# A change to a kernel

A Trainium2 kernel in raw Bass. Each change is traced through the code before it is run; then its result is given, and at the end why.

## The inputs

From the reference program:

~~~python
kernel_name = 'mk_flamingo_gated_d2_seqx_r8_3cb2fe'
~~~

The reference program's inputs, by name, type and shape:

~~~text
x: float32 [4, 256, 256]
ctx_2048: float32 [4, 256, 256]
mask_BxS2_if1: int32 [4, 256]
g_xattn: float32 [2]
g_ffn: float32 [2]
L0_xattn_Wh: float32 [2, 128, 128]
L0_xattn_wg_w: float32 [256, 256]
L0_xattn_wo_w: float32 [256, 256]
L0_xattn_gn_gamma: float32 [256]
L0_xattn_gn_beta: float32 [256]
L0_ffn_router_w: float32 [8, 256]
L0_ffn_gate_w: float32 [8, 176, 256]
L0_ffn_up_w: float32 [8, 176, 256]
L0_ffn_down_w: float32 [8, 256, 176]
L1_xattn_w_q: float32 [256, 256]
L1_xattn_w_k: float32 [64, 256]
L1_xattn_w_v: float32 [64, 256]
L1_xattn_w_o: float32 [256, 256]
L1_xattn_b_o: float32 [256]
L1_ffn_w_gate: float32 [256, 1024]
L1_ffn_w_up: float32 [256, 1024]
L1_ffn_w_down: float32 [1024, 256]
~~~

## The kernel

This version passes the check below. Parts that the changes do not touch are left out, as marked.

~~~python
import numpy as np
import concourse.bass as bass
from concourse import mybir
from contextlib import ExitStack
P = 128
BATCH, SEQ, DIM = 4, 256, 256
TOKENS = BATCH * SEQ
TILES = TOKENS // P
KT = DIM // P
UNIT = 512
UNITS = TOKENS // UNIT
UNIT_TILES = UNIT // P
RET_HEADS, RET_HD = 2, 128
EXPERTS, EXPERT_I = 8, 176
SLOTS = TILES + EXPERTS - 1
SORTED_LOADS = (0, 2, 7)
EXPERT_R = EXPERT_I - P
HEADS, GROUPS, HD = 32, 8, 8
PER_GROUP = HEADS // GROUPS
QUADS = 4
HALVES = GROUPS // QUADS
# ... lines 22 to 30 stand in the diff
def build_program(nc, a, out):
    F32, F32R, BF16, I32 = mybir.dt.float32, mybir.dt.float32r, mybir.dt.bfloat16, mybir.dt.int32
    ALU = mybir.AluOpType
    ACT = mybir.ActivationFunctionType
    AX = mybir.AxisListType.X
    ctx = ExitStack()
    with ctx:
        def sb(name, shape, dt=F32):
            return ctx.enter_context(nc.sbuf_tensor(name, shape, dt))
        sems = {}
        def sem(name):
            if name not in sems:
                sems[name] = ctx.enter_context(nc.semaphore(name))
            return sems[name]
        x_sb = sb("x_sb", [P, TILES, DIM])
# ... lines 46 to 63 left out
        small_c = sb("small_c", [P, 103])
        tri = sb("tri", [P, 2, P], BF16)
        tg = sb("tg", [P, 4])
        bo_t = beta
# ... lines 68 to 70 left out
        padselr = sb("padselr", [1, P], F32R)
        padrow = sb("padrow", [1, TOKENS], F32R)
# ... lines 73 to 86 left out
        r_slot = sb("r_slot", [P, SLOTS, EXPERTS])
        slot_f = sb("slot_f", [P, SLOTS])
        slot_expert = sb("slot_expert", [P, SLOTS], I32)
# ... lines 90 to 95 left out
        vaug = sb("vaug", [P, TILES, GROUPS, 32])
        mx = sb("mx", [P, 2, 2, QUADS, HALVES, PER_GROUP])
        nmx = sb("nmx", [P, 2, 2, 2 * HEADS], F32R)
        nmT = sb("nmT", [2 * HEADS, 2, SEQ], F32R)
        rden = sb("rden", [P, 2, HALVES, QUADS])
# ... lines 101 to 103 left out
        sorted_x = region[:, 0, 0:SLOTS * DIM].rearrange("p (s n) -> p s n", s=SLOTS)
        sorted_y = region[:, 1, 0:SLOTS * DIM].rearrange("p (s n) -> p s n", s=SLOTS)
        own_y = region[:, 0, 3840:5888].rearrange("p (k n) -> p k n", k=TILES)
        xn1 = region[:, 1, 4096:6144].rearrange("p (k n) -> p k n", k=TILES)
        pt0 = [region[:, u, 0:4096].rearrange("p (j h n) -> p j h n", j=QUADS, h=PER_GROUP) for u in range(2)]
        pt1 = [region[:, u, 4096:6144].rearrange("p (j h n) -> p j h n", j=QUADS, h=PER_GROUP) for u in range(2)]
# ... lines 110 to 117 left out
        mask_row = sT[0:1, :, :, :].rearrange("p s t n -> p (s t n)").bitcast(I32)
        amat = sb("amat", [P, RET_HEADS, 4 * P])
        aneg = silu[:, :, 0:3 * P]
        qhi = sb("qhi", [P, 2, HALVES, SEQ], F32R)
# ... lines 122 to 128 stand in the diff
            wh = brief("wh", [P, RET_HEADS, RET_HD])
            decay = brief("decay", [P, RET_HEADS, 3 * P])
            wg = brief("wg", [P, KT, DIM])
            wo0 = brief("wo0", [P, KT, DIM])
            e_down2 = brief("e_down2", [EXPERT_R, EXPERTS, DIM])
        kblk_all = sb("kblk", [P, 2, HALVES, QUADS, SEQ], F32R)
        kblk = [[kblk_all[:, s, q, :, :] for q in range(HALVES)] for s in range(2)]
# ... lines 136 to 139 left out
        x_sorted = nc.dram_tensor("x_sorted", (SLOTS * P, DIM), F32, kind="Internal").ap()
        y_sorted = nc.dram_tensor("y_sorted", (SLOTS * P, DIM), F32, kind="Internal").ap()
        banks = [ctx.enter_context(nc.psum_tensor(f"bank{i}", [P, UNIT], F32)) for i in range(8)]
        KINDS = {"main": (0, 1, 2, 3), "turn": (4, 5), "tok": (6, 7),
                 "max": (0, 1, 2), "exp": (3, 4, 5), "wide": (0, 1, 2, 3, 4, 5),
                 "turn1": (6,), "tok1": (7,), "last": (6, 7)}
        fills, occupant, turns = {}, {}, {}
        def acquire(pe, stage, i, kind):
            n = turns.get(kind, 0)
            turns[kind] = n + 1
            bank = KINDS[kind][n % len(KINDS[kind])]
            if bank in occupant:
                before, m = occupant[bank]
                pe.wait_ge(sem(before + "_taken"), m + 1)
            occupant[bank] = (stage, i)
            fills[stage, i] = banks[bank][:, :]
            return fills[stage, i]
        def filled(eng, stage, i):
            eng.wait_ge(sem(stage + "_ready"), i + 1)
            return fills[stage, i]
        def ready(ins, stage):
            ins.then_inc(sem(stage + "_ready"), 1)
        def taken(ins, stage):
            ins.then_inc(sem(stage + "_taken"), 1)
        def score_fill(n):
            q, c = divmod(n, 12)
            return (q, c, 0, slice(0, 4)) if c < 4 else (q, (c - 4) // 2, 1, slice(c % 2 * 2, c % 2 * 2 + 2))
        def weight_fill(n):
            q, c = divmod(n, 12)
            return (q, c // 2, 0, slice(c % 2 * 2, c % 2 * 2 + 2)) if c < 8 else (q, c - 8, 1, slice(0, 4))
        def tile_cols(k):
            return slice(k * P, (k + 1) * P)
# ... lines 172 to 179 left out
        def _(pe):
            def mm(dst, lhsT, rhs, first, last):
                return pe.matmul(dst, lhsT, rhs, start=first, stop=last)
# ... lines 183 to 271 left out
            dst = acquire(pe, "rank", 0, "main")[:, 0:(TILES + 1) * EXPERTS].rearrange("p (k e) -> p k e", e=EXPERTS)
            pe.matmul(dst[:, 0:TILES, :], tri[:, 0, :], onehot16[:, :, :], start=True, stop=False, skip_group_check=True)
            for k in range(TILES):
                later = TILES - k
                ins = pe.matmul(dst[:, k + 1:TILES + 1, :], tri[:, 1, :],
                                onehot16[:, k, :].unsqueeze(1).to_broadcast([P, later, EXPERTS]),
                                start=False, stop=(k == TILES - 1), skip_group_check=True)
            ready(ins, "rank")
            def queries(b, n):
# ... lines 281 to 284 left out
                seq = slice(b * SEQ, (b + 1) * SEQ)
                dst = acquire(pe, "qp", b, "tok1")
                pe.wait_ge(sem("ln2_taken"), 2 * b + 2)
                for q in range(HALVES):
                    for t in range(KT):
                        ins = mm(dst[:, q * SEQ:(q + 1) * SEQ], wq[:, t, tile_cols(q)], xT[:, t, seq], t == 0, t == KT - 1)
                ready(ins, "qp")
            def query_stack(b, one):
                s = b % 2
                pe.wait_ge(sem("qp_taken"), b + 1)
                for q in range(HALVES):
                    for h in range(2):
                        dst = acquire(pe, "qs", 4 * b + 2 * q + h, one)
                        for e in range(2):
                            hg = 2 * h + e
                            mm(dst[:, e * SEQ:(e + 1) * SEQ], selr[:, hg * P:(hg + 1) * P], qhi[:, s, q, :], True, False)
                            ins = mm(dst[:, e * SEQ:(e + 1) * SEQ], selr[:, (4 + hg) * P:(5 + hg) * P], qlo[:, s, q, :], False, True)
                        ready(ins, "qs")
            def keys(b, one):
                s = b % 2
                seq = slice(b * SEQ, (b + 1) * SEQ)
                dst = acquire(pe, "kp", b, one)
                if b == 0:
                    loaded(pe, "w1", 4)
                for t in range(KT):
                    ins = mm(dst[:, 0:SEQ], wk[:, t, :], ctxT[:, t, seq], t == 0, t == KT - 1)
                ready(ins, "kp")
                dst = acquire(pe, "vp", b, one)
                for r in range(2):
                    for t in range(KT):
                        w = GROUPS * HD
                        ins = mm(dst[:, r * w:(r + 1) * w], ctxT[:, t, tile_cols(2 * b + r)], wv[:, t, :], t == 0, t == KT - 1)
                ready(ins, "vp")
                if b == 0:
                    pe.wait_ge(sem("sel_made"), 2)
# ... lines 320 to 333 stand in the diff
                dst = acquire(pe, "sa", 24 * b + n, "max").rearrange("p (j m) -> p j m", m=(nt + 1) * P)
                pe.matmul(dst, qst[:, s, q, hg, tile_cols(nt)], kblk[s][q][:, quads, 0:(nt + 1) * P],
                          start=True, stop=False, skip_group_check=True)
                diagonal = dst[:, :, nt * P:(nt + 1) * P]
                ready(pe.matmul(diagonal, identb[:, :], causb[:, 0:diagonal.shape[1], :], start=False, stop=True,
                                skip_group_check=True), "sa")
            def neg_turn(b, kind):
                s = b % 2
                for nt in range(2):
                    dst = acquire(pe, "nmT", 2 * b + nt, kind)
                    pe.wait_ge(sem("nm_made"), 2 * b + nt + 1)
                    ready(pe.transpose(dst[0:2 * HEADS, 0:P], nmx[:, s, nt, :].bitcast(F32), ident[:, :]), "nmT")
            def weights(b, n):
                s = b % 2
                q, j, mt, heads = weight_fill(n)
                if n == 0:
# ... lines 350 to 367 stand in the diff
                if c < PER_GROUP:
                    f = 4 * i + c
                    dst = acquire(pe, "avT", f, "turn1")
                    if c == 0:
                        pe.wait_ge(sem("av_taken"), 4 * b + 2 + nt + 1)
                    for q in range(HALVES):
                        ins = pe.transpose(dst[:, tile_cols(q)], avT[nt][:, q, c * P:(c + 1) * P], ident[:, :])
                    ready(ins, "avT")
                elif c == PER_GROUP:
                    pe.wait_ge(sem("avT_taken"), 4 * i + 4)
                    turn_pair("atT", i, att[:, i % 2, :], "turn1")
                else:
                    dst = acquire(pe, "res2", i, "tok1")[:, 0:DIM]
                    pe.wait_ge(sem("atT_taken"), i + 1)
                    for t in range(KT):
# ... lines 383 to 389 stand in the diff
                turn_pair("sx", i, sorted_x[:, i, :], "turn")
            def slot_gate_up(i):
                expert = pe.value_load(slot_expert[0:1, i:i + 1], min_val=0, max_val=EXPERTS - 1)
                dst = acquire(pe, "sg", i, "main")[:, 0:2 * EXPERT_I]
                pe.wait_ge(sem("sx_taken"), i + 1)
                for t in range(KT):
                    ins = mm(dst, sT[:, i % 2, t, :], e_gu[:, t, bass.ds(expert, 1), :].rearrange("p e n -> p (e n)"),
                             t == 0, t == KT - 1)
                ready(ins, "sg")
                return expert
            def slot_act_turn(i):
                dst = acquire(pe, "sa_t", i, "turn")
                pe.wait_ge(sem("sg_taken"), i + 1)
                pe.transpose(dst[:, 0:P], sact[:, i % 2, 0:P], ident[:, :])
                ready(pe.transpose(dst[0:EXPERT_R, P:2 * P], sact[:, i % 2, P:EXPERT_I], ident[:, :]), "sa_t")
            def slot_down(i, expert):
                dst = acquire(pe, "sy", i, "tok")[:, 0:DIM]
                pe.wait_ge(sem("sa_t_taken"), i + 1)
                one = bass.ds(expert, 1)
                mm(dst, sT[:, 2 + i % 2, 0, :], e_down[:, one, :].rearrange("p e n -> p (e n)"), True, False)
                ready(mm(dst, sT[0:EXPERT_R, 2 + i % 2, 1, :], e_down2[:, one, :].rearrange("p e n -> p (e n)"), False, True), "sy")
# ... lines 411 to 415 left out
            for i in range(SLOTS + 1):
                if i + 2 < SLOTS:
                    slot_turn(i + 2)
                if i + 1 < SLOTS:
                    expert.append(slot_gate_up(i + 1))
                if i >= 1:
# ... lines 422 to 427 stand in the diff
            for n in range(24):
                scores(0, n)
# ... lines 430 to 452 stand in the diff
                c = j * 2 * P + blk * P
                for stage, w in (("fg", f_gate), ("fu", f_up)):
                    dst = acquire(pe, stage, 4 * g + j, "wide")
                    for t in range(KT):
                        ins = mm(dst, w[:, t, c:c + P], xT[:, t, us], t == 0, t == KT - 1)
                    ready(ins, stage)
            def down(k, kind, tiles):
                u, c = k // UNIT_TILES, (k % UNIT_TILES) * P
                dst = (acquire(pe, "res3", k, kind) if tiles.start == 0 else fills["res3", k])[:, 0:DIM]
                for m in tiles:
                    ins = mm(dst, hs[u][:, m, c:c + P], f_down[:, m, :], m == 0, m == FFN_MT - 1)
                if tiles.stop == FFN_MT:
                    ready(ins, "res3")
# ... lines 466 to 469 left out
            for n in range(8):
                gate_up(n // 4, n % 4)
                for c in range(2 * n, min(2 * n + 2, 12)):
                    finish(BATCH - 1, c)
# ... lines 474 to 484 left out
            for k in range(UNIT_TILES, TILES):
                down(k, "wide", range(4))
            pe.wait_ge(sem("hs_made"), 16)
            for k in range(UNIT_TILES, TILES):
                down(k, "wide", range(4, FFN_MT))
        @block.sync
        def _(sp):
            for k in range(0, TILES, 2):
                load(sp, f"x{k}", x_sb[:, k:k + 2, :], a["x"][k:k + 2].rearrange("k p n -> p k n"))
                if k == 0:
                    load(sp, "wh", wh[:, :, :], a["wh"])
                    for u in range(UNITS):
                        us = slice(u * UNIT, (u + 1) * UNIT)
# ... lines 498 to 515 left out
            sp.dma_start(x_sorted.rearrange("(s p) n -> p s n", p=P),
                         zero[:, :].unsqueeze(1).to_broadcast([P, SLOTS, DIM])).then_inc(sem("sorted_zeroed"), 16)
# ... lines 518 to 528 left out
            for n, first in enumerate(SORTED_LOADS):
                end = (SORTED_LOADS + (SLOTS,))[n + 1]
# ... lines 531 to 533 left out
            for i in range(SLOTS):
# ... lines 535 to 539 left out
            for b in range(BATCH):
                sp.wait_ge(sem("nmT_taken"), 2 * b + 2)
                for piece in range(2):
                    rows = slice(piece * HEADS, (piece + 1) * HEADS)
                    dst = qst[24 + piece:P:32, b % 2, :, :, :]
                    sp.dma_start(dst.rearrange("p q h n -> p (q h) n").bitcast(F32),
                                 nmT[rows, b % 2, :].bitcast(F32))\
                      .then_inc(sem("max_rows"), 16)
            for k in range(TILES):
                sp.wait_ge(sem("res3_taken"), k + 1)
                sp.dma_start(out[k], x_sb[:, k, :]).then_inc(sem("stored"), 16)
            sp.wait_ge(sem("stored"), 16 * TILES)
        @block.gpsimd
        def _(pool):
            pool.memset(zero[:, :], 0.0).then_inc(sem("zero_set"), 1)
            pool.memset(power[:, :], -0.5).then_inc(sem("power_set"), 1)
            pool.memset(vaug[:, :, :, :], 1.0).then_inc(sem("ones_set"), 1)
# ... lines 557 to 559 left out
            def inverse_std(layer, k, eps):
                pool.wait_ge(sem(f"mv{layer}"), k + 1)
                pool.tensor_scalar(veps[:, layer, k:k + 1], mv[:, layer, k, 1:2], eps, None, ALU.add)\
                    .then_inc(sem("veps"), 1)
                chain[0] += 1
                pool.wait_ge(sem("veps"), chain[0])
                pool.tensor_tensor(out=rstd[:, layer, k:k + 1], in0=veps[:, layer, k:k + 1],
                                   in1=power[:, :], op=ALU.pow).then_inc(sem(f"rstd{layer}"), 1)
            for k in range(TILES):
                inverse_std(0, k, LN_EPS)
            for k in range(TILES + 4):
                if k < TILES:
# ... lines 572 to 603 stand in the diff
                                        bass.IndirectOffsetOnAxis(ap=place[:, k:k + 1], axis=0))\
                    .then_inc(sem(f"y_back{k // 2}"), 16)
                if k == 1:
                    pool.wait_ge(sem("y_back0"), 32)
                    for t in range(2):
# ... lines 609 to 620 stand in the diff
                        js = slice(n % 2 * 2, n % 2 * 2 + 2)
                        pool.wait_ge(sem("sb_taken"), 24 * b + 12 * q + (4, 8, 10, 12)[n])
                        block = pt0[q][:, js, :, 0:P] if n < 2 else pt1[q][:, js, :, :]
                        pool.affine_select(out=block, in_=block, compare_op=ALU.is_ge, fill=0.0, base=0,
# ... lines 625 to 632 stand in the diff
            for k in (TILES - 2, TILES - 1):
                inverse_std(3, k, LN_EPS)
        @block.scalar
        def _(act):
            def ln_turn(layer, k):
                src = filled(act, f"ln{layer}", k)
                taken(act.activation(xT[:, :, tile_cols(k)], src[:, 0:DIM].rearrange("p (t n) -> p t n", t=KT), ACT.Copy),
                      f"ln{layer}")
            for i in range(4):
                u, h = divmod(i, RET_HEADS)
                taken(act.activation(kT0[:, h, u * UNIT:(u + 1) * UNIT], filled(act, "rk", i), ACT.Copy), "rk")
            for k in range(TILES):
                ln_turn(0, k)
            for i in range(4):
                h, u = divmod(i, UNITS)
                taken(act.activation(qT0[:, h, u * UNIT:(u + 1) * UNIT], filled(act, "rq", i), ACT.Copy), "rq")
            loaded(act, "gates", 2)
            act.activation(tg[:, :], gates[:, :], ACT.Tanh).then_inc(sem("tanh"), 1)
            for k in range(TILES):
                b, t = divmod(k, 2)
                src = filled(act, "rv", k)[:, 0:256].rearrange("p (h n) -> p h n", h=2)
                taken(act.activation(v0[:, t, :, b * P:(b + 1) * P], src, ACT.Copy), "rv")
            for i in range(4):
                st, h = divmod(i, 2)
                dst = o_sb[:, st:TILES:2, h * P:(h + 1) * P]
                taken(act.activation(dst, filled(act, "ro", i).rearrange("p (b e) -> p b e", b=BATCH), ACT.Copy), "ro")
            loaded(act, "sel", 3)
            act.activation(selr[:, :], sel_in[:, 0:10 * P], ACT.Copy).then_inc(sem("sel_made"), 1)
            act.activation(padselr[:, :], sel_in[0:1, 10 * P:11 * P], ACT.Copy).then_inc(sem("sel_made"), 1)
            for k in range(TILES + 3):
                if k < TILES:
                    src = filled(act, "wyT", k)
                    if k >= 2:
                        act.wait_ge(sem("res0_ready"), k - 1)
                    taken(act.activation(actT[:, k % 2, :, :], src[:, 0:DIM].rearrange("p (t n) -> p t n", t=KT),
                                         ACT.Copy), "wyT")
                if k >= 3:
                    ln_turn(1, k - 3)
            act.wait_ge(sem("vdiff"), 1)
            act.activation(r_s[:, 3, :], r_s[:, 2, :], ACT.Exp).then_inc(sem("vexp"), 1)
            def keys(b):
                s = b % 2
                src = filled(act, "kp", b)
                if b >= 2:
                    act.wait_ge(sem("ks_ready"), 2 * b - 2)
                act.activation(khl[:, s, :], src[:, 0:SEQ], ACT.Copy).then_inc(sem("k_high"), 1)
                src = filled(act, "vp", b)[:, 0:2 * GROUPS * HD].rearrange("p (k g d) -> p k g d", k=2, g=GROUPS)
                if b == 0:
                    act.wait_ge(sem("ones_set"), 1)
# ... lines 682 to 692 stand in the diff
                if n != QUERIES_AT + 4:
                    return
                s = b % 2
                src = filled(act, "qp", b).rearrange("p (q n) -> p q n", q=HALVES)
# ... lines 697 to 699 left out
            def query_stack(b):
                s = b % 2
                for q in range(HALVES):
                    for h in range(2):
                        src = filled(act, "qs", 4 * b + 2 * q + h).rearrange("p (h n) -> p h n", h=2)
                        if b >= 2:
                            act.wait_ge(sem("sb_ready"), 24 * (b - 1))
# ... lines 707 to 713 stand in the diff
                    act.wait_ge(sem("sg_ready"), i - 1)
                taken(act.activation(sT[:, i % 2, :, :], src, ACT.Copy), "sx")
            def slot_silu(i):
                src = filled(act, "sg", i)[:, 0:EXPERT_I]
# ... lines 718 to 724 left out
            for i in range(SLOTS):
                if i + 2 < SLOTS:
                    slot_turn(i + 2)
                if i + 1 < SLOTS:
                    slot_silu(i + 1)
                src = filled(act, "sa_t", i)
                if i >= 2:
                    act.wait_ge(sem("sy_ready"), i - 1)
                act.activation(sT[:, 2 + i % 2, 0, :], src[:, 0:P], ACT.Copy)
                taken(act.activation(sT[0:EXPERT_R, 2 + i % 2, 1, :], src[0:EXPERT_R, P:2 * P], ACT.Copy), "sa_t")
            def neg_turn(b):
                if b >= 2:
                    act.wait_ge(sem("max_rows"), 16 * 2 * (b - 1))
                for nt in range(2):
                    src = filled(act, "nmT", 2 * b + nt)[0:2 * HEADS, 0:P]
                    taken(act.activation(nmT[:, b % 2, tile_cols(nt)], src, ACT.Copy), "nmT")
            def exponentials(b, n):
                q, j, mt, heads = weight_fill(n)
                src = filled(act, "sb", 24 * b + n)
# ... lines 744 to 751 stand in the diff
                                     bias=padcol[:, key:key + 1], scale=float(HD) ** -0.5), "sb")
            def value_turn(b):
                for q in range(HALVES):
                    for nt in range(2):
                        src = filled(act, "av", 4 * b + 2 * q + nt)
                        if b >= 1:
                            act.wait_ge(sem("avT_ready"), 8 * (b - 1) + 4 * nt + 4)
                        taken(act.activation(avT[nt][:, q, :], src, ACT.Copy), "av")
            def finish(b, n):
                nt, c = divmod(n, 6)
                i = 2 * b + nt
                if c == PER_GROUP:
                    src = filled(act, "atT", i)[:, 0:DIM]
# ... lines 765 to 770 stand in the diff
            for n in range(24):
                queries(1, n)
# ... lines 773 to 780 stand in the diff
                        finish(b - 1, n // 2)
                    if b + 2 < BATCH:
                        queries(b + 2, n)
                    if n == NEGATE_AT and b + 1 < BATCH:
# ... lines 785 to 790 stand in the diff
                act.wait_ge(sem("fu_taken"), i + 1)
                if g >= 2 and j == 0:
                    act.wait_ge(sem("compared"), 3 * (g - 1))
                u, blk = divmod(g, FFN_BLOCKS)
# ... lines 795 to 797 left out
            for i in range(4 * FFN_BLOCKS * UNITS):
# ... lines 799 to 801 left out
                src = filled(act, "fg", i)
                if i >= 2:
                    act.wait_ge(sem("fu_taken"), i - 1)
                taken(act.activation(silu[:, i % 2, :], src, ACT.Silu), "fg")
                for c in range(2 * i, min(2 * i + 2, 12)):
                    finish(BATCH - 1, c)
# ... lines 808 to 811 left out
        def _(dve):
# ... lines 813 to 818 left out
            def norm(layer, k):
# ... lines 820 to 825 left out
                dve.tensor_scalar(dst, x_sb[:, k, :], mv[:, layer, k, 0:1], rstd[:, layer, k:k + 1],
                                  ALU.subtract, ALU.mult).then_inc(sem(f"xn{layer}"), 1)
            for k in range(TILES + 2):
                if k < TILES:
                    if k % 2 == 0:
                        loaded(dve, f"x{k}")
                    stat(0, k, x_sb[:, k, :])
# ... lines 833 to 836 left out
            for h in range(RET_HEADS):
                src = filled(dve, "rs", h)[:, 0:3 * P]
                taken(dve.tensor_tensor(out=aneg[:, h, :], in0=src, in1=decay[:, h, :], op=ALU.mult), "rs")
                dve.wait_ge(sem("rs_taken"), h + 1)
# ... lines 841 to 861 left out
            def gn_scale(k):
                dve.wait_ge(sem("rstd4"), k + 1)
                dve.wait_ge(sem("gn_z"), k + 1)
                dve.scalar_tensor_tensor(out=o_sb[:, k, :], in0=o_sb[:, k, :], scalar=rstd[:, 4, k:k + 1], in1=beta[:, :],
                                         op0=ALU.mult, op1=ALU.add).then_inc(sem("gn_y"), 1)
# ... lines 867 to 902 left out
            for u in range(UNITS):
                src = filled(dve, "log", u)[:, 0:UNIT_TILES * EXPERTS].rearrange("p (k e) -> p k e", e=EXPERTS)
                taken(dve.tensor_copy(logit[:, UNIT_TILES * u:UNIT_TILES * (u + 1), :], src), "log")
# ... lines 906 to 908 left out
            step(dve.tensor_tensor(out=r_b[:, :, :], in0=r_a[:, :, :], in1=each(small_c[:, 8:16], TILES, 1), op=ALU.mult))
# ... lines 910 to 913 left out
            step(dve.scalar_tensor_tensor(out=r_a[:, :, :], in0=onehot[:, :, :], scalar=DEAD,
                                          in1=logit[:, :, :], op0=ALU.mult, op1=ALU.add))
# ... lines 916 to 918 left out
            rank = filled(dve, "rank", 0)[:, 0:(TILES + 1) * EXPERTS].rearrange("p (k e) -> p k e", e=EXPERTS)
            step(dve.tensor_copy(r_s[:, 6, :], rank[:, TILES, :]))
            step(dve.tensor_tensor(out=r_b[:, :, :], in0=each(r_s[:, 6, :], TILES), in1=each(small_c[:, 16:24], EXPERTS, 1),
                                   op=ALU.is_gt))
            step(dve.reduce_sum(r_s[:, 7, :], r_b[:, :, :], AX))
            step(dve.tensor_tensor(out=r_a[:, :, :], in0=each(r_s[:, 7, :], EXPERTS, 1),
                                   in1=small_c[:, 24:88].rearrange("p (e f) -> p e f", e=EXPERTS), op=ALU.mult))
            step(dve.reduce_sum(r_s[:, 8, :], r_a[:, :, :], AX))
            taken(dve.tensor_tensor(out=r_b[:, :, :], in0=rank[:, 0:TILES, :], in1=each(r_s[:, 8, :], TILES, 1),
                                    op=ALU.add), "rank")
# ... lines 929 to 932 left out
            step(dve.scalar_tensor_tensor(out=r_s[:, 10, :], in0=r_s[:, 7, :], scalar=float(P), in1=r_s[:, 8, :],
                                          op0=ALU.mult, op1=ALU.add))
            step(dve.tensor_tensor(out=r_slot[:, :, :], in0=each(r_s[:, 10, :], SLOTS, 1),
                                   in1=each(small_c[:, 88:88 + SLOTS], EXPERTS), op=ALU.is_le))
# ... lines 937 to 940 left out
            step(dve.tensor_scalar(r_s[:, 4, :], r_s[:, 3, :], 1.0, None, ALU.add))
            step(dve.reciprocal(r_s[:, 5, :], r_s[:, 4, :]))
            step(dve.tensor_scalar(r_s[:, 11, :], r_s[:, 5, :], tg[:, 2:3], None, ALU.mult))
            def key_low(b):
                s = b % 2
                dve.wait_ge(sem("k_high"), b + 1)
# ... lines 947 to 954 stand in the diff
                if i >= 2:
                    dve.wait_ge(sem("sa_t_ready"), i - 1)
                taken(dve.tensor_tensor(out=sact[:, i % 2, :], in0=src, in1=silu[:, i % 2, 0:EXPERT_I], op=ALU.mult), "sg")
            slot_product(0)
            for i in range(SLOTS + 1):
                if i + 1 < SLOTS:
                    slot_product(i + 1)
                if i >= 1:
                    taken(dve.tensor_copy(sorted_y[:, i - 1, :], filled(dve, "sy", i - 1)[:, 0:DIM]), "sy")
            def expert_residual(k):
                dve.wait_ge(sem(f"y_back{k // 2}"), 32)
                dve.scalar_tensor_tensor(out=x_sb[:, k, :], in0=own_y[:, k, :], scalar=r_s[:, 11, k:k + 1],
                                         in1=x_sb[:, k, :], op0=ALU.mult, op1=ALU.add).then_inc(sem("x2"), 1)
                dve.wait_ge(sem("x2"), k + 1)
                stat(2, k, x_sb[:, k, :])
            def low_parts(b):
                s = b % 2
                dve.wait_ge(sem("q_high"), b + 1)
                src = filled(dve, "qp", b).rearrange("p (q n) -> p q n", q=HALVES)
                if b >= 2:
                    dve.wait_ge(sem("qs_ready"), 4 * b - 4)
                taken(dve.tensor_tensor(out=qlo[:, s, :, :], in0=src, in1=qhi[:, s, :, :].bitcast(F32),
                                        op=ALU.subtract), "qp")
            def row_maxima(b, n):
                q, hg, nt, quads = score_fill(n)
                src = filled(dve, "sa", 24 * b + n).rearrange("p (j m) -> p j m", m=(nt + 1) * P)
                taken(dve.reduce_max(mx[:, b % 2, nt, quads, q, hg], src, AX), "sa")
            def negate(b):
# ... lines 983 to 986 left out
                for nt in range(2):
                    m = mx[:, s, nt, :, :, :].rearrange("p j q h -> p (j q h)")
                    dve.tensor_scalar(nmx[:, s, nt, 0:HEADS], m, -1.0, None, ALU.mult).then_inc(sem("nm_high"), 1)
                    dve.wait_ge(sem("nm_high"), 2 * b + nt + 1)
                    dve.scalar_tensor_tensor(out=nmx[:, s, nt, HEADS:2 * HEADS], in0=m, scalar=-1.0,
                                             in1=nmx[:, s, nt, 0:HEADS].bitcast(F32), op0=ALU.mult,
                                             op1=ALU.subtract).then_inc(sem("nm_made"), 1)
            def finish(b, n):
                nt, c = divmod(n, 6)
                i = 2 * b + nt
                if c == 0 and i >= 2:
                    dve.wait_ge(sem("atT_ready"), i - 1)
                if c < PER_GROUP:
                    o = att[:, i % 2, :].rearrange("p (q j h d) -> p h q j d", q=HALVES, j=QUADS, h=PER_GROUP)
                    f = 4 * i + c
                    src = filled(dve, "avT", f)[:, 0:2 * P].rearrange("p (q j r) -> p q j r", q=HALVES, j=QUADS)
                    dve.reciprocal(rden[:, f % 2, :, :], src[:, :, :, HD]).then_inc(sem("rden_made"), 1)
                    dve.wait_ge(sem("rden_made"), f + 1)
                    taken(dve.tensor_tensor(out=o[:, c, :, :, :], in0=src[:, :, :, 0:HD],
# ... lines 1006 to 1025 stand in the diff
                queries(0, n)
            for n in range(24):
                row_maxima(0, n)
                if n % 4 == 3:
                    expert_residual(n // 4 + 2)
# ... lines 1031 to 1047 stand in the diff
                if step == 0:
                    dve.wait_ge(sem("abs_made"), 4 * g + 4)
                    if g >= 1:
                        dve.wait_ge(sem("hs_made"), 4 * g)
                    dve.tensor_tensor(out=cmp1[:, :, :], in0=m[:, 0:3, :], in1=m[:, 1:4, :], op=ALU.is_ge)\
# ... lines 1053 to 1057 left out
                elif step == 1:
                    dve.wait_ge(sem("compared"), 3 * g + 3)
                    dve.tensor_tensor(out=wins[:, 0:2, :], in0=cmp1[:, 0:2, :], in1=cmp2[:, :, :], op=ALU.add)\
# ... lines 1061 to 1063 left out
                    dve.tensor_tensor(out=wins[:, 3, :], in0=cmp1[:, 2, :], in1=cmp2[:, 1, :], op=ALU.add)\
                       .then_inc(sem("wins"), 1)
                    dve.wait_ge(sem("wins"), 7 * g + 3)
                    dve.tensor_tensor(out=wins[:, 0, :], in0=wins[:, 0, :], in1=cmp3[:, :], op=ALU.add)\
# ... lines 1068 to 1072 left out
                    dve.tensor_tensor(out=wins[:, 3, :], in0=wins[:, 3, :], in1=cmp3[:, :], op=ALU.add)\
# ... lines 1074 to 1084 left out
            for g in range(FFN_BLOCKS * UNITS):
# ... lines 1086 to 1088 left out
                for j in range(4):
                    i = 4 * g + j
                    u, blk = divmod(g, FFN_BLOCKS)
                    src = filled(dve, "fu", i)
                    dve.wait_ge(sem("fg_taken"), i + 1)
                    taken(dve.tensor_tensor(out=hs[u][:, 4 * blk + j, :], in0=src, in1=silu[:, i % 2, :], op=ALU.mult), "fu")
# ... lines 1095 to 1189 left out
~~~

## The check

Each version is built for the chip and then run in the instruction-level simulator with its race detector on. The run must end, and the outputs must be finite and agree with the reference within bounds. A version can fail by a data race, a semaphore race, a deadlock, NaN or inf, wrong values, a read of memory that it has not written, or a refusal by the build. The simulator fills memory that was never written with NaN and refuses most reads of bytes that still belong to an earlier tile.

## Change 1, to the kernel above

~~~diff
--- before.py
+++ after.py
@@ -22,9 +22,9 @@
 FFN_I = 1024
 FFN_MT = FFN_I // P
 FFN_BLOCKS = FFN_I // 4 // P
-LEAD = 6
+LEAD = 12
 QUERIES_AT = 10
-NEGATE_AT = 21
+NEGATE_AT = 15
 LN_EPS, GN_EPS = 1e-5, 1e-3
 MASKED = -float(2.0 ** 100)
 DEAD = -3.0e38
@@ -122,7 +122,6 @@
         qlo = sb("qlo", [P, 2, HALVES, SEQ], F32R)
         khl = sb("khl", [P, 2, SEQ], F32R)
         qst = sb("qst", [P, 2, HALVES, PER_GROUP, SEQ], F32R)
-        kst = sb("kst", [P, 2, HALVES, SEQ], F32R)
         with ExitStack() as early:
             def brief(name, shape):
                 return early.enter_context(nc.sbuf_tensor(name, shape, F32))
@@ -320,14 +319,15 @@
                     pe.wait_ge(sem("padrow_made"), 1)
                 pe.wait_ge(sem("kp_taken"), b + 1)
                 for q in range(HALVES):
-                    dst = acquire(pe, "ks", 2 * b + q, one)
+                    dst = acquire(pe, f"ks{q}", b, one)
                     mm(dst[:, 0:SEQ], selr[:, (8 + q) * P:(9 + q) * P], khl[:, s, :], True, False)
-                    ready(mm(dst[:, 0:SEQ], padselr[:, :], padrow[:, seq], False, True), "ks")
+                    ready(mm(dst[:, 0:SEQ], padselr[:, :], padrow[:, seq], False, True), f"ks{q}")
             def scores(b, n):
                 s = b % 2
                 q, hg, nt, quads = score_fill(n)
                 if n == 0:
-                    pe.wait_ge(sem("blocks_made"), 2 * QUADS * (b + 1))
+                    pe.wait_ge(sem("ks0_taken"), b + 1)
+                    pe.wait_ge(sem("ks1_taken"), b + 1)
                     pe.wait_ge(sem("qs_taken"), 4 * b + 4)
                     if b == 0:
                         loaded(pe, "caus", 2)
@@ -350,18 +350,18 @@
                     pe.wait_ge(sem("max_rows"), 16 * 2 * (b + 1))
                 dst = acquire(pe, "sb", 24 * b + n, "exp")
                 ready(mm(dst, kblk[s][q][:, j, tile_cols(mt)], qst[:, s, q, heads, mt * P:SEQ], True, True), "sb")
-            def values(b):
-                for q in range(HALVES):
+            def values(b, i):
+                q, nt = divmod(i, 2)
+                if nt == 0:
                     pe.wait_ge(sem("causal_done"), 8 * b + 4 * q + 4)
-                    for nt in range(2):
-                        dst = acquire(pe, "av", 4 * b + 2 * q + nt, "wide")
-                        pe.wait_ge(sem("vp_taken"), b + 1)
-                        for mt in range(nt + 1):
-                            for j in range(QUADS):
-                                rhs = pt0[q][:, j, :, tile_cols(nt)] if mt == 0 else pt1[q][:, j, :, :]
-                                ins = pe.matmul(dst[32 * j:32 * j + 32, :], vaug[:, 2 * b + mt, 4 * q + j, :], rhs,
-                                                start=(mt == 0), stop=(mt == nt), skip_group_check=True)
-                        ready(ins, "av")
+                dst = acquire(pe, "av", 4 * b + i, "wide")
+                pe.wait_ge(sem("vp_taken"), b + 1)
+                for mt in range(nt + 1):
+                    for j in range(QUADS):
+                        rhs = pt0[q][:, j, :, tile_cols(nt)] if mt == 0 else pt1[q][:, j, :, :]
+                        ins = pe.matmul(dst[32 * j:32 * j + 32, :], vaug[:, 2 * b + mt, 4 * q + j, :], rhs,
+                                        start=(mt == 0), stop=(mt == nt), skip_group_check=True)
+                ready(ins, "av")
             def finish(b, n):
                 nt, c = divmod(n, 6)
                 i = 2 * b + nt
@@ -383,7 +383,6 @@
                         ins = mm(dst, actT[:, i % 2, t, :], wo1[:, t, :], t == 0, t == KT - 1)
                     ready(ins, "res2")
             keys(0, "main")
-            keys(1, "main")
             def slot_turn(i):
                 if i in SORTED_LOADS:
                     pe.wait_ge(sem(f"sorted_loaded{SORTED_LOADS.index(i)}"), 16)
@@ -422,6 +421,7 @@
                     slot_down(i - 1, expert[i - 1])
                 if i < SLOTS:
                     slot_act_turn(i)
+            keys(1, "main")
             for n in range(QUERIES_AT, QUERIES_AT + 6, 2):
                 queries(0, n)
             query_stack(0, "main")
@@ -430,23 +430,27 @@
                 queries(1, n)
             query_stack(1, "exp")
             neg_turn(0, "turn1")
+            for n in range(LEAD):
+                scores(1, n)
             for b in range(BATCH):
-                if 1 <= b < BATCH - 1:
-                    query_stack(b + 1, "wide")
-                for n in range(-LEAD, 24):
+                for n in range(24):
                     if b + 1 < BATCH and n + LEAD < 24:
                         scores(b + 1, n + LEAD)
-                    if n >= 0:
-                        weights(b, n)
-                        if b >= 1 and n % 2 == 1:
-                            finish(b - 1, n // 2)
+                    weights(b, n)
+                    if b >= 1 and n % 2 == 1:
+                        finish(b - 1, n // 2)
                     if b + 2 < BATCH:
                         queries(b + 2, n)
                     if n == NEGATE_AT and b + 1 < BATCH:
                         neg_turn(b + 1, "turn1")
                 if b + 2 < BATCH:
                     keys(b + 2, "wide")
-                values(b)
+                    query_stack(b + 2, "wide")
+                for i in range(4):
+                    values(b, i)
+                    for n in range(i * LEAD // 4, (i + 1) * LEAD // 4):
+                        if b + 2 < BATCH:
+                            scores(b + 2, n)
             def gate_up(g, j):
                 u, blk = divmod(g, FFN_BLOCKS)
                 us = slice(u * UNIT, (u + 1) * UNIT)
@@ -572,32 +576,21 @@
                     inverse_std(4, k, GN_EPS)
                 if k >= 4:
                     inverse_std(1, k - 4, LN_EPS)
+            def clear_blocks(s):
+                for q in range(HALVES):
+                    pool.memset(kblk[s][q].bitcast(F32), 0.0).then_inc(sem("blocks_clear"), 1)
+            pool.wait_ge(sem("res0_ready"), TILES)
+            pool.wait_ge(sem("rs_taken"), RET_HEADS)
+            clear_blocks(0)
+            pool.wait_ge(sem("blocks_clear"), HALVES)
             pool.wait_ge(sem("placed"), 1)
             pool.wait_ge(sem("sorted_zeroed"), 16)
             for k in range(TILES):
                 pool.indirect_dma_start(x_sorted, bass.IndirectOffsetOnAxis(ap=place[:, k:k + 1], axis=0),
                                         xn1[:, k, :], None).then_inc(sem("tokens_sorted"), 16)
             pool.wait_ge(sem("tokens_sorted"), 16 * TILES)
-            def clear_blocks(s):
-                for q in range(HALVES):
-                    pool.memset(kblk[s][q].bitcast(F32), 0.0).then_inc(sem("blocks_clear"), 1)
-            def spread_keys(b):
-                s = b % 2
-                pool.wait_ge(sem("ks_taken"), 2 * b + 2)
-                if b < 2:
-                    pool.wait_ge(sem("blocks_clear"), HALVES * (b + 1))
-                else:
-                    pool.wait_ge(sem("sb_ready"), 24 * (b - 1))
-                for q in range(HALVES):
-                    for j in range(QUADS):
-                        rows = slice(32 * j, 32 * j + 32)
-                        pool.tensor_copy(kblk[s][q][rows, j, :], kst[rows, s, q, :])\
-                            .then_inc(sem("blocks_made"), 1)
-                pool.wait_ge(sem("blocks_made"), 2 * QUADS * (b + 1))
-            pool.wait_ge(sem("res0_ready"), TILES)
-            pool.wait_ge(sem("rs_taken"), RET_HEADS)
-            clear_blocks(0)
-            spread_keys(0)
+            pool.wait_ge(sem("sy_ready"), SLOTS)
+            clear_blocks(1)
             pool.wait_ge(sem("y_stored"), 16 * SLOTS)
             for k in range(TILES):
                 pool.indirect_dma_start(own_y[:, k, :], None, y_sorted,
@@ -609,12 +602,15 @@
                         inverse_std(2, t, LN_EPS)
             for n in range(1, TILES // 2):
                 pool.wait_ge(sem(f"y_back{n}"), 32)
-            for k in range(2, 4):
+            def add_bias(k):
+                pool.wait_ge(sem("bo_made"), 1)
+                pool.wait_ge(sem("xn2"), k + 1)
+                pool.tensor_tensor(out=x_sb[:, k, :], in0=x_sb[:, k, :], in1=bo_t[:, :], op=ALU.add)\
+                    .then_inc(sem("bias_added"), 1)
+            for k in range(2, TILES):
                 inverse_std(2, k, LN_EPS)
-            clear_blocks(1)
-            spread_keys(1)
-            for k in range(4, TILES):
-                inverse_std(2, k, LN_EPS)
+            for k in range(4):
+                add_bias(k)
             for b in range(BATCH):
                 for q in range(HALVES):
                     for n in range(4):
@@ -625,8 +621,8 @@
                                            pattern=[[0, 2], [0, PER_GROUP], [1, P]], channel_multiplier=-1)\
                             .then_inc(sem("causal_done"), 1)
                 if b + 2 < BATCH:
-                    pool.wait_ge(sem("causal_done"), 2 * QUADS * (b + 1))
-                    spread_keys(b + 2)
+                    for k in (2 * b + 4, 2 * b + 5):
+                        add_bias(k)
                 if b >= 1:
                     for k in (2 * b - 2, 2 * b - 1):
                         inverse_std(3, k, LN_EPS)
@@ -682,11 +678,13 @@
                 for t in range(2):
                     ins = act.activation(vaug[:, 2 * b + t, :, 0:HD], src[:, t, :, :], ACT.Copy)
                 taken(ins, "vp")
-                for q in range(HALVES):
-                    src = filled(act, "ks", 2 * b + q)[:, 0:SEQ]
-                    if b >= 2:
-                        act.wait_ge(sem("blocks_made"), 2 * QUADS * (b - 1))
-                    taken(act.activation(kst[:, s, q, :], src, ACT.Identity, bias=small_c[:, 1:2]), "ks")
+                if b < 2:
+                    act.wait_ge(sem("blocks_clear"), HALVES * (b + 1))
+                src = filled(act, "ks0", b)
+                for j in range(QUADS):
+                    rows = slice(32 * j, 32 * j + 32)
+                    ins = act.activation(kblk[s][0][rows, j, :], src[rows, 0:SEQ], ACT.Identity, bias=small_c[rows, 1:2])
+                taken(ins, "ks0")
             def queries(b, n):
                 if n in (QUERIES_AT, QUERIES_AT + 2):
                     ln_turn(2, 2 * b + (n - QUERIES_AT) // 2)
@@ -707,7 +705,6 @@
                         taken(act.activation(qst[:, s, q, 2 * h:2 * h + 2, :], src, ACT.Identity,
                                              bias=small_c[:, 0:1]), "qs")
             keys(0)
-            keys(1)
             def slot_turn(i):
                 src = filled(act, "sx", i)[:, 0:DIM].rearrange("p (t n) -> p t n", t=KT)
                 if i >= 2:
@@ -744,8 +741,8 @@
                 if n == 0 and b == 0:
                     act.wait_ge(sem("padcol_made"), 1)
                     act.wait_ge(sem("x2"), TILES)
-                if n == 0 and b >= 1:
-                    act.wait_ge(sem("av_ready"), 4 * b)
+                if n % 12 == 0 and b >= 1:
+                    act.wait_ge(sem("av_ready"), 4 * b - 2 + n // 6)
                 dst = pt0[q][:, j, heads, :] if mt == 0 else pt1[q][:, j, :, :]
                 key = 2 * b + mt
                 taken(act.activation(dst, src.rearrange("p (h n) -> p h n", n=SEQ - mt * P), ACT.Exp,
@@ -765,6 +762,7 @@
                     if i >= 2:
                         act.wait_ge(sem("res2_ready"), i - 1)
                     taken(act.activation(actT[:, i % 2, :, :], src.rearrange("p (t n) -> p t n", t=KT), ACT.Copy), "atT")
+            keys(1)
             for n in range(QUERIES_AT, QUERIES_AT + 6, 2):
                 queries(0, n)
             query_stack(0)
@@ -773,8 +771,6 @@
             query_stack(1)
             neg_turn(0)
             for b in range(BATCH):
-                if 1 <= b < BATCH - 1:
-                    query_stack(b + 1)
                 for n in range(24):
                     exponentials(b, n)
                     if b >= 1 and n % 2 == 1:
@@ -785,6 +781,7 @@
                         neg_turn(b + 1)
                 if b + 2 < BATCH:
                     keys(b + 2)
+                    query_stack(b + 2)
                 value_turn(b)
             def magnitude(i):
                 g, j = divmod(i, 4)
@@ -947,8 +944,17 @@
                 src = filled(dve, "kp", b)[64:128, 0:SEQ]
                 taken(dve.tensor_tensor(out=khl[64:128, s, :], in0=src, in1=khl[64:128, s, :].bitcast(F32),
                                         op=ALU.subtract), "kp")
+            def spread_keys(b):
+                s = b % 2
+                if b < 2:
+                    dve.wait_ge(sem("blocks_clear"), HALVES * (b + 1))
+                src = filled(dve, "ks1", b)
+                for j in range(QUADS):
+                    rows = slice(32 * j, 32 * j + 32)
+                    ins = dve.tensor_scalar(kblk[s][1][rows, j, :], src[rows, 0:SEQ], small_c[rows, 1:2], None, ALU.add)
+                taken(ins, "ks1")
             key_low(0)
-            key_low(1)
+            spread_keys(0)
             def slot_product(i):
                 src = filled(dve, "sg", i)[:, EXPERT_I:2 * EXPERT_I]
                 dve.wait_ge(sem("silu_made"), i + 1)
@@ -1006,20 +1012,19 @@
                                             in1=rden[:, f % 2, :, :].unsqueeze(3).to_broadcast([P, HALVES, QUADS, HD]),
                                             op=ALU.mult), "avT")
                 elif c > PER_GROUP:
+                    dve.wait_ge(sem("bias_added"), i + 1)
                     residual("res2", i, 1)
                     dve.wait_ge(sem("res2_taken"), i + 1)
-                    dve.tensor_tensor(out=x_sb[:, i, :], in0=x_sb[:, i, :], in1=bo_t[:, :], op=ALU.add)\
-                       .then_inc(sem("x3"), 1)
-                    dve.wait_ge(sem("x3"), i + 1)
                     stat(3, i, x_sb[:, i, :])
             loaded(dve, "bo")
             dve.tensor_scalar(bo_t[:, :], bo[:, :], tg[:, 1:2], None, ALU.mult).then_inc(sem("bo_made"), 1)
-            dve.wait_ge(sem("bo_made"), 1)
             def queries(b, n):
                 if n in (QUERIES_AT - 2, QUERIES_AT):
                     norm(2, 2 * b + (n - QUERIES_AT + 2) // 2)
                 elif n == QUERIES_AT + 6:
                     low_parts(b)
+            key_low(1)
+            spread_keys(1)
             expert_residual(0)
             expert_residual(1)
             for n in range(QUERIES_AT - 2, QUERIES_AT + 7, 2):
@@ -1031,17 +1036,21 @@
                 queries(1, n)
             negate(0)
             for b in range(BATCH):
-                for n in range(-LEAD, 24):
+                if b + 1 < BATCH:
+                    for n in range(LEAD):
+                        row_maxima(b + 1, n)
+                for n in range(24):
                     if b + 1 < BATCH and n + LEAD < 24:
                         row_maxima(b + 1, n + LEAD)
                         if n + LEAD == 23:
                             negate(b + 1)
-                    if b >= 1 and n >= 0 and n % 2 == 1:
+                    if b >= 1 and n % 2 == 1:
                         finish(b - 1, n // 2)
                     if b + 2 < BATCH:
                         queries(b + 2, n)
                 if b + 2 < BATCH:
                     key_low(b + 2)
+                    spread_keys(b + 2)
             def sparsify(g, step):
                 u, blk = divmod(g, FFN_BLOCKS)
                 m = absh[g % 2]
~~~

### Trace

1. The hunks, in order.
 - Constants: `LEAD` 6→12, `NEGATE_AT` 21→15.
 - SBUF: `kst` removed (2·2·256·4 = 4096 bytes per partition).
 - PE keys: stage `"ks"` (index `2*b+q`) becomes `ks0`/`ks1` (index b).
 - PE scores: waits on `ks0_taken`, `ks1_taken` replace `blocks_made`.
 - PE values: split into four calls.
 - PE order: `keys(1)` after the slots, a score lead before the batch loop, `query_stack(b+2)` right after `keys(b+2)`, scores interleaved with values.
 - Pool: `clear_blocks(0)` earlier, `clear_blocks(1)` after `sy_ready`, `spread_keys` gone, `add_bias` new (`bias_added`).
 - ACT: `ks0` copied straight into `kblk[s][0]`; `keys(1)` and `query_stack` moved; `av_ready` wait split.
 - DVE: new `spread_keys` writes `kblk[s][1]`; bias add and `x3` removed; row maxima order changed.

2. Space and overlay. `wh` 1024 + `decay` 3072 + `wg` 2048 + `wo0` 2048 = 8192 bytes per partition, and `e_down2` takes 8·256·4 = 8192 more. `kblk_all` is 2·2·4·256·4 = 16384, so if the closed `early` scope's bytes are reused in order, `kblk[0]` lies on the first four and `kblk[1]` on `e_down2`. Can an earlier clear hit live weights? `clear_blocks(0)` still follows `pool.wait_ge(sem("res0_ready"), TILES)` and `rs_taken` at `RET_HEADS`. `clear_blocks(1)` follows `pool.wait_ge(sem("sy_ready"), SLOTS)`, the last matmul reading `e_down2`. Further uses of the early weights stand in omitted lines; the wait pair guarding the first half is the same one.

3. `blocks_clear`. Pool raises it to 2, waits for `HALVES` = 2, and later raises it to 4. Consumers with b = 0 need 2 and with b = 1 need 4. The second pair cannot begin before the first has landed, so no wait at 2 is met by a mixture. Batches 2 and 3 need no clear, because only the diagonal blocks are rewritten.

4. Startup order for b = 0. PE: kp, vp, `kp_taken` ≥ 1, `ks0`, `ks1`. ACT: kp to `khl` (`k_high`), vp, then `blocks_clear` ≥ 2, `ks0`. DVE: `key_low(0)`, `blocks_clear` ≥ 2, `ks1`. Pool reaches the clear after its norm loop, which needs neither keys nor slots. `ks0` and `ks1` are consecutive `main` acquisitions and so sit in different banks. Each is read by one engine, and `acquire` waits on the matching `ks0_taken` or `ks1_taken`. No cycle appears.

5. For b = 1, keys come after all slots on PE, ACT and DVE alike. `blocks_clear` ≥ 4 needs `sy_ready` = SLOTS, which PE has issued by then, and the earlier Pool waits from `placed` on concern only sorting (`placed`, `sorted_zeroed`, `tokens_sorted`). The DVE calls `key_low(1)`, `spread_keys(1)` precede the expert residuals; Pool gets past `clear_blocks(1)` without those residuals. This closes.

6. New operands. ACT reads PSUM `src[rows, 0:SEQ]` with a [32,1] bias and writes SBUF on the same rows; DVE does likewise with one PSUM tensor input and a pointer scalar from `small_c[rows, 1:2]`. The Trainium skill's PSUM page allows both engines reads of PSUM, and a single PSUM tensor input for VectorE. Starts are 0, 32, 64, 96. Pool's `add_bias` touches only SBUF. All are legal.

7. The removed wait `sb_ready ≥ 24*(b-1)` before overwriting `kblk[b%2]` for b ≥ 2: is the reuse ordered? ACT has passed `filled(act, "sb", 24*0+23)`, i.e. `sb_ready` ≥ 24, before `keys(2)`. DVE's `key_low(2)` waits on `k_high`, raised by ACT after that point. Both writers would follow the last read by `weights(0, 23)`.

8. The rename must reach every user of `"ks"`. Increments before the change came only from `ready(..., "ks")` in PE keys and `taken(..., "ks")` in ACT. After it, `ready(..., f"ks{q}")` raises `ks0_ready` and `ks1_ready`. Who still names the old stage? In ACT `keys(b)`, printed between the `filled(act, "kp", b)` line and the `k_high` activation, stand:
 `if b >= 2:`
 `act.wait_ge(sem("ks_ready"), 2 * b - 2)`
 The ACT hunk starts at old line 682, below these lines, and the previous hunk ends at line 632. They are therefore unchanged.

9. Following it: `sem("ks_ready")` is created on demand by name, so the build gets a fresh semaphore with value 0. For b = 0 and b = 1 the wait is skipped. At the end of the b = 0 iteration, ACT calls `keys(2)`, passes `kp_ready` ≥ 3, and waits for `ks_ready` ≥ 2. No printed line now increments `ks_ready`; keys fills happen only in PE `keys`, whose body is shown with the new names. ACT stays there for ever.

10. Consequences: `k_high` never reaches 3, so DVE stops in `key_low(2)`; `kp_taken` never reaches 3, so PE stops in `keys(2, "wide")` before the `ks0` fill; `value_turn(0)` never runs on ACT; stores wait for `res3_taken`.

11. Does anything fail earlier, during batch 0? `add_bias(k)` waits `xn2` ≥ k+1, after the norm has read `x_sb[:, k, :]`, and `finish` waits `bias_added` ≥ i+1 before the residual. In the Pool sequence, `inverse_std(2, k)` up to 7 needs the DVE residuals done during row maxima of batch 0, which need no Pool bias. PE's lead `scores(1, 0..11)` cycles banks 0, 1, 2, and DVE drains them with `row_maxima(1, 0..11)` first in its loop, then n+12 up to 23. Order agrees on both sides.

12. `NEGATE_AT` 15: DVE calls `negate(1)` at n + 12 = 23, n = 11, and PE and ACT turn at n = 15. That order closes. Values splitting: `values(b, i)` gives q, nt = 0,0; 0,1; 1,0; 1,1, the same fill order as before.

13. Weighing: the layout, clearing and bias moves hold on the printed lines. The orphaned `ks_ready` wait blocks ACT at `keys(2)` on every schedule, and no earlier race was found. The forecast is a hang at the first reuse of the key buffers.

Verdict before the run: it deadlocks (chance of passing: 3 in 100).

### Result

The version deadlocked.

~~~text
DeadlockException: Deadlock detected!
simulate(): machine quiescent with 20 timeline(s) still parked — deadlock:
  core 0 I-1326: parked on SemWait { wait: SyncWait { sync_type: semaphore, id: 140, ant_name: Some("kp_taken"), wait_mode: sem_ge_imm, wait_value: Some(3), wait_reg: None }, receive_overhead_ns: 12 }
  core 0 I-2303: parked on SemWait { wait: SyncWait { sync_type: semaphore, id: 172, ant_name: Some("nmT_taken"), wait_mode: sem_ge_imm, wait_value: Some(6), wait_reg: None }, receive_overhead_ns: 0 }
  core 0 I-2559: parked on SemWait { wait: SyncWait { sync_type: semaphore, id: 175, ant_name: Some("sb_taken"), wait_mode: sem_ge_imm, wait_value: Some(28), wait_reg: None }, receive_overhead_ns: 35 }
  core 0 I-3010: parked on SemWait { wait: SyncWait { sync_type: semaphore, id: 242, ant_name: Some("ks_ready"), wait_mode: sem_ge_imm, wait_value: Some(2), wait_reg: None }, receive_overhead_ns: 8 }
[cut]
~~~

## Trying a fix

Steps 8 and 9 found it: I-3010 is ACT in `keys(2)`, parked on `ks_ready` at 2 · 2 − 2 = 2; `kp_taken` at 3 is PE behind it. The repair must name the last `khl` reader two batches back: `ks1_ready` at `b - 1`. The listing is cut.

~~~diff
--- before.py
+++ after.py
@@ -671,5 +671,5 @@
                 src = filled(act, "kp", b)
                 if b >= 2:
-                    act.wait_ge(sem("ks_ready"), 2 * b - 2)
+                    act.wait_ge(sem("ks1_ready"), b - 1)
                 act.activation(khl[:, s, :], src[:, 0:SEQ], ACT.Copy).then_inc(sem("k_high"), 1)
                 src = filled(act, "vp", b)[:, 0:2 * GROUPS * HD].rearrange("p (k g d) -> p k g d", k=2, g=GROUPS)
~~~

PE raises `ks1_ready` once per batch, after both `khl` matmuls, so `keys(2)` needs 1 and `keys(3)` needs 2; both counts exist by then. Increments not counted come later from PE, so no semaphore race follows. Batches 2 and 3 now run for the first time: the bank order, the reused `kblk` halves and eight `bias_added` counts close on the printed lines. A left-out use of `x3` or another removed name is the remaining risk. Chance of passing: 85 in 100.

The patched version passed the check.

The run confirms that the renamed wait ends the hang and that the check finds no further fault; the patched version was not run on a chip. The patch cures the fault: it restores the guard on `khl`, adds no order beyond it and gives up no part of the change. "Batches 2 and 3 now run for the first time" is off both ways: PE, parked in `keys(2)`, had already run `queries(2, n)`, and it had not run `weights(1, n)`. "The repair must name" is too strong: ACT waits for `sb_ready` at 24 before `keys(2)` and at 48 before `keys(3)`, and PE raises those counts after the `khl` matmuls two batches back, so by the code dropping the wait would end the hang too (not run). The hunks were not tested one by one.

## Why change 1 failed

The deciding rule comes from the code: a wait needs an increment under its own name, and `sem()` accepts any name. Before the change, `ready(..., "ks")` fed this wait with two counts per batch. One count now suffices, because the Trainium skill's PSUM page states that matmuls complete in program order. By the code a chip would hang too (not run).

The trace in hindsight. The forecast was right. Step 8 decided it: it named the old stage's increments, asked who still names that stage, and checked that the ACT lines lie between hunks. Step 9 gave the value 2. One clause of step 10 is off: the sync engine does not get as far as the stores' `res3_taken` waits, since it is parked before them at `nmT_taken` ≥ 6 (I-2303).

The further uses of step 2's early weights stand in left-out lines. The patched version differs from the failing one only in this wait and passed, so the checker found no fault in the doubts of steps 2, 3, 5 and 7 or in the bias moves of step 11. The trace named no second fault, and none showed.

To carry over. When a change renames or splits a semaphore stage in a kernel whose helper creates semaphores by name, list every wait on the old name, including those between hunks and those skipped in the first trips, and find an increment for each with its new count, or show that another wait already gives its order and drop it.
